# A change to a kernel

A Trainium2 kernel in raw Bass. Each change is traced through the code before it is run; then its result is given, and at the end why.

## The inputs

From the reference program:

~~~python
kernel_name = 'mk_gnn_ffn_d1_gnn_r8_3fff4c'
~~~

The reference program's inputs, by name, type and shape:

~~~text
x: float32 [12500, 256]
src: int32 [212500]
dst: int32 [212500]
edge_type_8: int32 [212500]
L0_gnn_weight: float32 [8, 256, 256]
L0_gnn_sl_w: float32 [256, 256]
L0_gnn_sl_b: float32 [256]
L0_ffn_W_fx: float32 [256, 512]
L0_ffn_b_fx: float32 [512]
L0_ffn_W_x: float32 [256, 512]
L0_ffn_b_x: float32 [512]
L0_ffn_W_slice: float32 [64, 64]
L0_ffn_b_slice: float32 [64]
L0_ffn_W_q: float32 [64, 64]
L0_ffn_W_k: float32 [64, 64]
L0_ffn_W_v: float32 [64, 64]
L0_ffn_W_out: float32 [512, 256]
L0_ffn_b_out: float32 [256]
L0_ffn_temperature: float32 [1, 8, 1, 1]
~~~

## The kernel

This version passes the check below. Parts that the changes do not touch are left out, as marked.

~~~python
from contextlib import ExitStack
import numpy as np
import concourse.bass as bass
from concourse import mybir
ALU = mybir.AluOpType
ACT = mybir.ActivationFunctionType
AX_X = mybir.AxisListType.X
F32 = mybir.dt.float32
BF16 = mybir.dt.bfloat16
I32 = mybir.dt.int32
U32 = mybir.dt.uint32
ENG = mybir.EngineType
P = 128
N, D, R, E = 12500, 256, 8, 212500
DH = D // P
EPS = 1e-5
TILES = -(-N // P)
NP = TILES * P
CPT = -(-E // N)
LOC = 12
CHUNKS = TILES * CPT
EP = CHUNKS * P
assert EP >= E
TPT = 7
TURNS = TILES // TPT
MC = TPT * CPT
RING = TPT * P
PLANES = DH * R
KEYS = R * LOC
KW = DH * KEYS
assert TURNS * TPT == TILES and MC <= P and KEYS <= P
PAD_TYPE = 64
BATCH = ((0, 5), (5, 9), (9, 13), (13, 17))
# ... lines 34 to 40 stand in the diff
MW = D + 1
H, C, G = 8, 64, 64
HG = H * G
ROW = HG + D
def heads(a):
    return a.rearrange("p (h g) -> p h g", h=H)
def per_head(a):
    return a.rearrange("p (h a) -> p h a", a=1).to_broadcast((P, H, G))
# ... lines 49 to 54 left out
def program(nc, x, src, dst, typ, w_rel, sl_w, sl_b, w_fx, b_fx, w_x, b_x, w_slice, b_slice,
            w_q, w_k, w_v, w_out, b_out, temp, out):
    table = nc.dram_tensor("table", (NP, D), F32, kind="Internal").ap()
    sums = nc.dram_tensor("sums", (MROWS, MP), F32, kind="Internal").ap()
    starts = nc.dram_tensor("starts", (CHUNKS,), I32, kind="Internal").ap()
    mid = nc.dram_tensor("mid", (NP, ROW), F32, kind="Internal").ap()
    with ExitStack() as whole:
        def sb(scope, name, shape, dt=F32):
            return scope.enter_context(nc.sbuf_tensor(name, shape, dt))
        def ps(scope, name, shape, dt=F32):
            return scope.enter_context(nc.psum_tensor(name, shape, dt))
        live = []
        def sem(name):
            live.append(nc.alloc_semaphore(name=name))
            return live[-1]
# ... lines 70 to 73 left out
        passed = nc.alloc_semaphore(name="passed")
        ident = sb(whole, "ident", [P, P])
        ones = sb(whole, "ones", [P, P])
        tok = sb(whole, "tok", [P, 4, D])
        tok_sum = sb(whole, "tok_sum", [P, 4])
# ... lines 79 to 84 stand in the diff
            start_row = sb(graph, "start_row", [1, CHUNKS], I32)
            flag = sb(graph, "flag", [1, 1], I32)
            bfull = sb(graph, "bfull", [P, HG])
            wxs = sb(graph, "wxs", [P, DH, HG])
# ... lines 89 to 99 stand in the diff
            sl = sb(scope, "o_sl", [P, KEPT, ROW])
            bo = sb(scope, "o_bo", [P, D])
            bo_in = sem("o_bo_in")
            sl_in = [sem(f"o_sl_in{k}") for k in range(KEPT)]
            with ExitStack() as inner:
                token_stage(nc, inner, sb, ps, sem, w_fx, b_fx, w_q, w_k, w_v, w_out, ident, tok, tok_sum, mix,
                            b_out, mid, bo, bo_in, sl, sl_in)
            with ExitStack() as inner:
# ... lines 108 to 114 stand in the diff
    stats = sb(scope, "p_stats", [P, TPT, 6])
    mv = sb(scope, "p_mv", [P, TPT, 2])
# ... lines 117 to 122 stand in the diff
    rows = sb(scope, "p_rows", [MC, 2, 4, 2, P])
    key = sb(scope, "p_key", [MC, 2, 2, P])
    place = sb(scope, "p_place", [MC, 2, P])
    junk = sb(scope, "p_junk", [MC, 2, P])
    ends = sb(scope, "p_ends", [MC, 3, TURNS])
# ... lines 128 to 143 left out
    p_cols = ps(scope, "pp_cols", [P, 2, 512])
    p_small = ps(scope, "pp_small", [P, 512])
    p_fold = ps(scope, "pp_fold", [P, 2, 512])
    const_ok = sem("const_ok")
    masks_ok = sem("masks_ok")
    lap_ok = sem("lap_ok")
    acc_ok = sem("acc_ok")
    ones_col = sem("ones_col")
# ... lines 152 to 155 left out
    x_in = [sem(f"x_in{b}") for b in range(XR)]
    stats_ok = sem("stats_ok")
    mv_ok = sem("mv_ok")
# ... lines 159 to 164 stand in the diff
    rows_ok = sem("rows_ok")
# ... lines 166 to 170 left out
    cols_ok = sem("cols_ok")
# ... lines 172 to 184 left out
    EDGE_TURNS = TURNS // 2
# ... lines 186 to 189 left out
    def edges(a, e, shift=0):
        n = 2 * MC * P
        return a[e * n + shift:(e + 1) * n + shift].rearrange("(e c p) -> c e p", e=2, p=P)
    with nc.Block() as block:
        @block.sync
        def _(sp):
# ... lines 196 to 247 left out
        def _(pool):
# ... lines 249 to 261 left out
            for n, ahead in enumerate((3, 0)):
                for k in range(1, TPT + (ahead > 0)):
                    if n * TPT + k > 1:
                        pool.wait_ge(lap_ok, n * TPT + k - 1)
                    nc.gpsimd.affine_select(out=most[:, n:n + 1], in_=most[:, n:n + 1], compare_op=ALU.is_gt,
                                            fill=float(P * k), base=k * CPT - ahead, pattern=[[0, 1]],
                                            channel_multiplier=-1).then_inc(lap_ok, 1)
            nc.gpsimd.iota(lap[:, 0, :], pattern=[[RING, TURNS]], base=0, channel_multiplier=0,
                           allow_small_or_imprecise_dtypes=True).then_inc(lap_ok, 1)
# ... lines 271 to 278 stand in the diff
                for h in range(DH):
                    dve.wait_ge(sl_ps, h + 1)
                    nc.vector.tensor_copy(slT[:, h, :], p_sl[:, h, 0:D]).then_inc(sl_ok, 1)
                dve.wait_ge(sl_ps, DH + 1)
                dve.wait_ge(sl_ok, DH)
                nc.vector.tensor_tensor(slT[:, :, :], slT[:, :, :], p_sl[:, 0:1, 0:D].to_broadcast((P, DH, D)), ALU.subtract).then_inc(sl_ok, 1)
            def edge_turn(e):
                b = e % 2
                dve.wait_ge(rows_ok, e + 1)
                if e >= 2:
                    dve.wait_ge(cols_ps, e - 1)
                start = rows[:, b, 0, :, 0:1]
                nc.vector.tensor_tensor(place[:, :, :], rows[:, b, 0, :, :], start.to_broadcast((MC, 2, P)), ALU.subtract).then_inc(loc_ok, 1)
                nc.vector.tensor_tensor(junk[:, :, :], rows[:, b, 0, :, :], rows[:, b, 3, :, :], ALU.subtract).then_inc(order_ok, 1)
                nc.vector.tensor_copy(ends[:, 1, 2 * e:2 * e + 2], rows[:, b, 0, :, 0])
                nc.vector.tensor_copy(ends[:, 2, 2 * e:2 * e + 2], rows[:, b, 0, :, P - 1]).then_inc(ends_ok, 1)
                dve.wait_ge(loc_ok, e + 1)
                nc.vector.scalar_tensor_tensor(out=key[:, b, :, :], in0=rows[:, b, 1, :, :], scalar=float(LOC), in1=place[:, :, :],
                                               op0=ALU.mult, op1=ALU.add).then_inc(key_ok, 1)
                dve.wait_ge(order_ok, e + 1)
                nc.vector.tensor_reduce(ends[:, 0, 2 * e:2 * e + 2], junk[:, :, :], AX_X, ALU.max).then_inc(ends_ok, 1)
            def judge():
                first, last = ends[:, 1, :], ends[:, 2, :]
# ... lines 302 to 319 left out
            def temperature():
# ... lines 321 to 325 left out
                nc.vector.tensor_scalar(rtmp[:, :], rtmp[:, :], -1.0, None, ALU.mult).then_inc(tmp_ok, 1)
            def fold(j):
# ... lines 328 to 330 left out
                if j == 2 * DH:
                    nc.vector.tensor_tensor(heads(bfull[:, :]), heads(p_fold[:, 0, :]), per_head(rtmp[:, :]), ALU.mult).then_inc(wx_ok, 1)
                elif j % 2 == 0:
                    nc.vector.tensor_copy(wxT[:, :, :], p_fold[0:C, :, :].rearrange("p a (b n) -> p (a b) n", n=P)).then_inc(wx_ok, 1)
# ... lines 335 to 356 stand in the diff
                if FOLD_AT <= i < FOLD_AT + DH:
                    h = i - FOLD_AT
                    if h == 0:
                        dve.wait_ge(rel_in, 16 * (DH + 1))
# ... lines 361 to 376 stand in the diff
            nc.vector.tensor_scalar(flag[:, :], p_small[0:1, 0:1], 0.5, None, ALU.is_gt).then_inc(flag_ok, 1)
            dve.wait_ge(flag_ok, 1)
            dve.wait_ge(rel_ok, DH)
            dve.wait_ge(hn_ok, TURNS)
        @block.scalar
        def _(act):
            def convert(e):
                b = e % 2
                act.wait_ge(raw_in, (e + 1) * 64)
                if e >= 2:
                    act.wait_ge(cols_ps, e - 1)
                    act.wait_ge(key_ok, e - 1)
                    act.wait_ge(ends_ok, 2 * e - 2)
                nc.scalar.activation(rows[:, b, :, :, :], raw[:, :, :, :], ACT.Copy).then_inc(rows_ok, 1)
            def columns(e):
                act.wait_ge(cols_ps, e + 1)
                nc.scalar.activation(srcs[:, 2 * e * MC:2 * (e + 1) * MC], p_cols[:, e % 2, 0:2 * MC], ACT.Copy)
                nc.scalar.activation(keys[:, 2 * e * MC:2 * (e + 1) * MC], p_cols[:, e % 2, 2 * MC:4 * MC], ACT.Copy).then_inc(cols_ok, 1)
            def deviation(i):
                act.wait_ge(var_ok, i + 1)
# ... lines 397 to 411 stand in the diff
            pe.wait_ge(sl_in, 16 * DH)
# ... lines 413 to 417 left out
            nc.tensor.matmul(p_sl[:, 0, 0:D], pick[:, :], slT[:, DH - 1, :], start=True, stop=True).then_inc(sl_ps, 1)
# ... lines 419 to 427 left out
            for j in range(2 * DH + 1):
# ... lines 429 to 431 left out
                for n in range(H):
# ... lines 433 to 437 left out
                    else:
                        e = nc.tensor.matmul(p_small[:, n * G:(n + 1) * G], wxT[:, n, :], ws[:, :], start=True, stop=True)
                e.then_inc(wx_ps, 1)
# ... lines 441 to 450 stand in the diff
    p_acc = ps(scope, "ap_acc", [P, 512])
    p_tok = ps(scope, "sp_tok", [P, 4, D])
    p_lg = ps(scope, "sp_lg", [P, HG])
# ... lines 454 to 459 left out
    deg = sb(scope, "s_deg", [P, 2])
# ... lines 461 to 473 stand in the diff
    one_idx = sb(scope, "g_idx", [P, 1], U32)
    row_idx = sb(scope, "g_row_idx", [P, 1], U32)
# ... lines 476 to 487 left out
    consts = sem("a_consts")
    idx_ok = sem("a_idx_ok")
    gathered = [sem(f"a_gathered{c}") for c in range(CPT)]
    built = sem("a_built")
    summed = sem("a_summed")
    added = sem("a_added")
    folded = sem("a_folded")
    cleared = sem("a_cleared")
# ... lines 496 to 522 left out
    deg_ok = sem("s_deg_ok")
# ... lines 524 to 531 stand in the diff
    xT_ok = sem("s_xT_ok")
    lg_ps = sem("s_lg_ps")
    lg_ok = sem("s_lg_ok")
    least_ok = sem("s_least_ok")
    ex_ok = sem("s_ex_ok")
    inv_ok = sem("s_inv_ok")
    sw_ok = sem("s_sw_ok")
    tok_ps = sem("s_tok_ps")
    swT_ps = sem("s_swT_ps")
    swT_ok = sem("s_swT_ok")
    sx_out = [sem(f"s_sx_out{k}") for k in range(TPT)]
    sum_ok = sem("s_sum_ok")
# ... lines 544 to 554 stand in the diff
    def slot(k):
        return slice(k * P, (k + 1) * P)
    def load_own(sp, i, k):
# ... lines 558 to 560 left out
        sp.dma_start(hrow[:, k, :], table[bass.ds(t * P, P), :]).then_inc(bs_in[k], 16)
    def store_slices(sp, i, k):
        t = i * TPT + k
        sp.wait_ge(swT_ok, t + 1)
        sp.sem_inc(passed, 1)
        sp.dma_start(mid[bass.ds(t * P, P), :], sx[:, k, :]).then_inc(sx_out[k], 16)
    def tile_dve(dve, i, k, n, general=False):
        t = i if general else i * TPT + k
        turn = i
# ... lines 570 to 581 left out
        if n == S_XS:
# ... lines 583 to 585 left out
            nc.vector.scalar_tensor_tensor(out=sx[:, k, HG:ROW], in0=m[:, 0:D] if general else p_acc[:, 0:D], scalar=deg[:, 1:2],
                                           in1=bs[:, k, :], op0=ALU.mult, op1=ALU.add).then_inc(xs_ok, 1)
        if n == S_STATS:
            dve.wait_ge(xs_ok, t + 1)
            nc.vector.bn_stats(stats[:, :], sx[:, k, HG:ROW]).then_inc(stats_ok, 1)
        if n == S_AGGR:
# ... lines 592 to 617 stand in the diff
        if n == S_SW:
            behind(dve, swT_ps, t)
            behind(dve, tok_ps, t)
# ... lines 621 to 635 stand in the diff
    def copy_hT(act, t):
# ... lines 637 to 654 stand in the diff
            copy_hT(act, t)
        if n == S_STD:
            deviation(act, t)
# ... lines 658 to 663 left out
    def tile_pe(pe, i, k, n, general=False):
        t = i if general else i * TPT + k
        if n == S_HT:
            pe.wait_ge(bs_in[k], i * 32 + 32)
            behind(pe, xT_ok, t if general else t - 1)
            behind(pe, own_ok, t)
            for h in range(DH):
                e = nc.tensor.transpose(p_x[:, h * P:(h + 1) * P], hrow[:, k, h * P:(h + 1) * P], ident[:, :])
            e.then_inc(hT_ps, 1)
        if n == S_OWN:
            pe.wait_ge(hT_ok, t + 1)
            for h in range(DH):
                e = nc.tensor.matmul(p_x[:, 0:D], hT[:, h, :], slT[:, h, :], start=(h == 0), stop=(h == DH - 1))
            e.then_inc(own_ps, 1)
        if n == S_XT:
            behind(pe, xT_ok, t)
            pe.wait_ge(own_ok, (t + 1 if general else min(t + 2, TILES)) if isinstance(t, int) else t + 1 if general else t + 2)
            pe.wait_ge(xn_ok, t + 1)
            for h in range(DH):
                e = nc.tensor.transpose(p_x[:, h * P:(h + 1) * P], xn[:, k, h * P:(h + 1) * P], ident[:, :])
            e.then_inc(xT_ps, 1)
        for h in range(DH):
# ... lines 686 to 692 stand in the diff
                    e.then_inc(lg_ps, 1)
        for j in range(4):
            if n == S_TOK:
                pe.wait_ge(sw_ok, t + 1)
                e = nc.tensor.matmul(p_tok[:, j, :], sw[:, j * P:(j + 1) * P], xn[:, k, :],
                                     start=(isinstance(t, int) and t == 0 and j % 2 == 0), stop=False, skip_group_check=True)
# ... lines 699 to 709 stand in the diff
        for back in range(BACK - 1, BACK + 3):
            turn, at = (i, k - back) if k >= back else (i - 1, k - back + TPT)
            if at < 0:
                turn, at = turn - 1, at + TPT
            if isinstance(turn, int) and (turn < 0 or turn >= TURNS):
                continue
            found.append((turn, at, (back - BACK) * CPT))
        return found
    ZPART = MROWS * MP // P // 2
    def general_pool(pool):
        pool.wait_ge(g_zeroed, 32)
        nc.gpsimd.iota(trash[:, :], pattern=[[0, 1]], base=TRASH, channel_multiplier=1,
# ... lines 722 to 728 stand in the diff
            pool.wait_ge(g_idx_ok, j + 1)
            pool.sem_inc(passed, 1)
            pool.indirect_dma_start(out=rows[:, 0, :], out_offset=None, in_=table,
                                    in_offset=bass.IndirectOffsetOnAxis(ap=one_idx[:, 0:1], axis=0)).then_inc(g_rows_in, 16)
            pool.wait_ge(g_wide_ok, j + 1)
            pool.sem_inc(passed, 1)
            pool.wait_ge(g_row_idx_ok, j + 1)
            pool.sem_inc(passed, 1)
# ... lines 737 to 741 left out
    def general_act(act):
        def turn(j, first, last):
            if not first:
                act.wait_ge(g_rows_in, j * 16)
                act.sem_inc(passed, 1)
            nc.scalar.activation(one_idx[:, 0:1], srcs[:, bass.ds(j, 1)], ACT.Copy).then_inc(g_idx_ok, 1)
# ... lines 748 to 750 left out
            nc.scalar.activation(gT[:, :, :], p_chunk[:, 1, 0:D].rearrange("p (h n) -> p h n", h=DH), ACT.Copy).then_inc(g_gT_ok, 1)
            act.wait_ge(g_comb_ps, j + 1)
# ... lines 753 to 771 stand in the diff
                dve.wait_ge(g_row_idx_ok, j)
                dve.wait_ge(g_mask_ok, j)
                dve.sem_inc(passed, 1)
# ... lines 775 to 801 left out
            for r in range(R):
# ... lines 803 to 809 left out
                nc.vector.scalar_tensor_tensor(out=msg[:, 0:D], in0=part(r), scalar=mask[:, r:r + 1],
                                               in1=msg[:, 0:D], op0=ALU.mult, op1=ALU.add).then_inc(g_msg_ok, 1)
        several(dve, CHUNKS, turn)
        def tile(t, first, last):
            for n in range(-CPT, STEPS):
                if n == S_SW and last:
                    dve.wait_ge(inv_ok, TILES)
                    nc.vector.tensor_scalar(inv[:, 0, :], inv[:, 0, :], real[:, 0:1], None, ALU.mult).then_inc(real_ok, 1)
                    dve.wait_ge(real_ok, 3)
# ... lines 819 to 825 stand in the diff
                pe.wait_ge(g_same_ok, j)
            nc.tensor.matmul(p_chunk[:, 0, 0:P], ones[:, :], diag[:, :], start=True, stop=True).then_inc(g_dst_ps, 1)
# ... lines 828 to 849 left out
    def general_sp(sp):
# ... lines 851 to 853 left out
        def chunk(j, first, last):
            if not first:
                sp.wait_ge(g_dt_ok, j)
                sp.sem_inc(passed, 1)
            for n, a in enumerate((dst, typ)):
                sp.dma_start(raw[:, n:n + 1], a[bass.ds(j * P, P)].rearrange("(p a) -> p a", a=1)).then_inc(g_raw_in, 16)
        several(sp, CHUNKS, chunk)
        sp.wait_ge(g_scattered, CHUNKS * 16)
        def turn(t, first, last):
# ... lines 863 to 865 left out
            sp.dma_start(m[:, :], sums[bass.ds(t * P, P), 0:MW]).then_inc(m_in, 16)
            sp.dma_start(bs[:, 0, :], x[bass.ds(t * P, P), :]).then_inc(bs_in[0], 16)
            sp.dma_start(hrow[:, 0, :], table[bass.ds(t * P, P), :]).then_inc(bs_in[0], 16)
            sp.wait_ge(swT_ok, t + 1)
            sp.sem_inc(passed, 1)
            sp.dma_start(mid[bass.ds(t * P, P), :], sx[:, 0, :]).then_inc(sx_out[0], 16)
        several(sp, TILES, turn)
        sp.wait_ge(sx_out[0], TILES * 16)
# ... lines 874 to 880 stand in the diff
                    for turn, at, off in beside(i, k):
                        if off == 2 * CPT:
                            store_slices(sp, turn, at)
                def turn(i, first, last):
                    for k in range(TPT):
# ... lines 886 to 893 stand in the diff
                general_sp(sp)
        @block.gpsimd
# ... lines 896 to 901 stand in the diff
                                    pattern=[[0, 1]], channel_multiplier=-1).then_inc(real_ok, 1)
            general = pool.value_load(flag[0:1, 0:1], min_val=0, max_val=1)
            with pool.If(general == 0):
# ... lines 905 to 912 stand in the diff
                                pool.sem_inc(passed, 1)
                            pool.indirect_dma_start(
                                out=rows[:, c, :], out_offset=None, in_=table,
                                in_offset=bass.IndirectOffsetOnAxis(ap=idx[:, k, c:c + 1], axis=0),
                            ).then_inc(gathered[c], 16)
                several(pool, TURNS, turn, 2)
            with pool.Else():
# ... lines 920 to 926 stand in the diff
                    p = i * TPT + k
                    behind(act, summed, (p - 4) * CPT)
                    nc.scalar.activation(idx[:, k, :], srcs[:, bass.ds(p * CPT, CPT)], ACT.Copy).then_inc(idx_ok, 1)
                def clear(i, k):
                    t = i * TPT + k
# ... lines 932 to 939 stand in the diff
                        for turn, at, off in work:
# ... lines 941 to 962 stand in the diff
                def build(i, k, n):
# ... lines 964 to 975 left out
                def add(q, c, at, first):
                    if not first:
                        dve.wait_ge(added, q)
                    dve.wait_ge(summed, q + 1)
                    a = acc[:, :, bass.ds(at, LOC)]
                    nc.vector.tensor_tensor(a, a, p_chunk[:, c % BANKS, 0:KW].rearrange("p (a l) -> p a l", l=LOC), ALU.add).then_inc(added, 1)
                for n in range(NB):
                    build(0, 0, n)
                def turn(i, first, last):
                    for k in range(TPT):
# ... lines 986 to 992 stand in the diff
                            dve.wait_ge(folded, i * 2)
                        for c in range(CPT):
                            q = p * CPT + c
                            _, at = nc.values_load_multi_w_load_instructions(
                                start_row[0:1, bass.ds(q, 1)], engines=(ENG.DVE,), min_val=0, max_val=RING - 1,
                                skip_runtime_bounds_check_because="the offsets lie inside the ring when the flag is clear")
                            for turn_, at_, off in work:
                                tile_dve(dve, turn_, at_, off + c)
                            add(q, c, at[0], first and k == 0 and c == 0)
                            for n, (c0, c1) in enumerate(BATCH):
# ... lines 1003 to 1012 stand in the diff
            nc.vector.tensor_copy(tok[:, :, :], p_tok[:, :, :]).then_inc(tok_ok, 1)
            dve.wait_ge(total_ps, 1)
            nc.vector.tensor_copy(tok_sum[:, :], p_x[:, 0:4]).then_inc(tok_ok, 1)
# ... lines 1016 to 1022 stand in the diff
                    p = i * TPT + k
                    q = p * CPT + c
                    for n, (c0, c1) in enumerate(BATCH):
                        if c == c0:
                            pe.wait_ge(built, p * NB + n + 1)
                    pe.wait_ge(gathered[c], p * 16 + 16)
                    back = BANKS if c >= BANKS else min(b for b in range(1, CPT) if (c - b) % CPT % BANKS == c % BANKS)
                    if not (first and k == 0 and c < BANKS):
                        pe.wait_ge(added, q - back + 1)
                    for h in range(DH):
                        e = nc.tensor.matmul(p_chunk[:, c % BANKS, h * KEYS:(h + 1) * KEYS], rows[:, c, h * P:(h + 1) * P],
                                             spot[:, c, :], start=True, stop=True)
                    e.then_inc(summed, 1)
                def messages(i, k, n):
                    t = i * TPT + k
                    if n == 0:
                        done = CPT * (t + BACK) - 3
                        pe.wait_ge(added, min(done, CHUNKS) if isinstance(done, int) else done)
                        if k == 0:
                            behind(pe, folded, i * 2)
                        behind(pe, xs_ok, t)
                    for a in range(n * PLANES // len(MSG), (n + 1) * PLANES // len(MSG)):
                        e = nc.tensor.matmul(p_acc[:, 0:MW], acc[:, a, slot(k)], w_sb[:, a // R, a % R, 0:MW],
# ... lines 1046 to 1066 stand in the diff
            for j in range(4):
                e = nc.tensor.matmul(p_x[:, j:j + 1], sw_sum[:, j * P:(j + 1) * P], ones[:, 0:1], start=True, stop=True)
            e.then_inc(total_ps, 1)
def token_stage(nc, scope, sb, ps, sem, w_fx, b_fx, w_q, w_k, w_v, w_out, ident, tok, tok_sum, mix,
# ... lines 1071 to 1093 left out
    def per_head(a):
        return a.rearrange("p (h a) -> p h a", a=1).to_broadcast((G, H, G))
    with nc.Block() as block:
        @block.sync
        def _(sp):
# ... lines 1099 to 1108 left out
        def _(dve):
# ... lines 1110 to 1144 left out
        def _(act):
# ... lines 1146 to 1148 left out
        def _(pe):
# ... lines 1150 to 1184 left out
def output_pass(nc, scope, sb, ps, sem, mid, out, mix, bo, bo_in, sl, sl_in):
# ... lines 1186 to 1192 left out
    with nc.Block() as block:
        @block.sync
        def _(sp):
# ... lines 1196 to 1201 left out
        def _(pool):
# ... lines 1203 to 1208 left out
        def _(pe):
# ... lines 1210 to 1218 left out
        def _(act):
# ... lines 1220 to 1225 left out
        def _(dve):
# ... lines 1227 to 1262 left out
~~~

## The check

Each version is built for the chip and then run in the instruction-level simulator with its race detector on. The run must end, and the outputs must be finite and agree with the reference within bounds. A version can fail by a data race, a semaphore race, a deadlock, NaN or inf, wrong values, a read of memory that it has not written, or a refusal by the build. The simulator fills memory that was never written with NaN and refuses most reads of bytes that still belong to an earlier tile.

## Change 1, to the kernel above

~~~diff
--- before.py
+++ after.py
@@ -34,7 +34,7 @@
 NB = len(BATCH)
 BANKS = 3
 BACK = 2
-TAIL = 4
+EARLY = 2
 MP = 261
 MROWS = NP + 2 * P
 TRASH = NP + P
@@ -79,6 +79,7 @@
         mix = sb(whole, "mix", [P, 4, D])
         with ExitStack() as graph:
             acc = sb(graph, "acc", [P, PLANES, RING + LOC])
+            idx = sb(graph, "a_idx", [P, TPT, CPT], U32)
             srcs = sb(graph, "srcs", [P, CHUNKS])
             keys = sb(graph, "keys", [P, CHUNKS])
             w_sb = sb(graph, "w_sb", [P, DH, R, MW])
@@ -89,11 +90,11 @@
             slT = sb(graph, "slT", [P, DH, D])
             with ExitStack() as scope:
                 prepare(nc, scope, sb, ps, sem, passed, x, src, dst, typ, w_rel, sl_w, sl_b, w_x, b_x, w_slice,
-                        b_slice, temp, table, starts, ident, ones, acc, srcs, keys, w_sb, start_row, flag,
+                        b_slice, temp, table, starts, ident, ones, acc, idx, srcs, keys, w_sb, start_row, flag,
                         bfull, wxs, slT)
             release()
             with ExitStack() as scope:
-                main_pass(nc, scope, sb, ps, sem, passed, x, dst, typ, table, sums, mid, ident, ones, acc,
+                main_pass(nc, scope, sb, ps, sem, passed, x, dst, typ, table, sums, mid, ident, ones, acc, idx,
                           srcs, keys, w_sb, start_row, flag, bfull, wxs, slT, tok, tok_sum)
             release()
         with ExitStack() as scope:
@@ -108,7 +109,7 @@
                 output_pass(nc, inner, sb, ps, sem, mid, out, mix, bo, bo_in, sl, sl_in)
 KEPT = 42
 def prepare(nc, scope, sb, ps, sem, passed, x, src, dst, typ, w_rel, sl_w, sl_b, w_x, b_x, w_slice, b_slice,
-            temp, table, starts, ident, ones, acc, srcs, keys, w_sb, start_row, flag, bfull, wxs, slT):
+            temp, table, starts, ident, ones, acc, idx, srcs, keys, w_sb, start_row, flag, bfull, wxs, slT):
     XR = 3
     x_t = sb(scope, "p_x", [P, XR, TPT, D])
     hn = sb(scope, "p_hn", [P, 2, TPT, D])
@@ -117,6 +118,7 @@
     var = sb(scope, "p_var", [P, TPT])
     std = sb(scope, "p_std", [P, TPT])
     rstd = sb(scope, "p_rstd", [P, TPT])
+    shift = sb(scope, "p_shift", [P, TPT])
     slw = sb(scope, "p_slw", [P, DH, D])
     pick = sb(scope, "p_pick", [P, P])
     raw = sb(scope, "p_raw", [MC, 4, 2, P], I32)
@@ -159,6 +161,7 @@
     var_ok = sem("var_ok")
     std_ok = sem("std_ok")
     rstd_ok = sem("rstd_ok")
+    shift_ok = sem("shift_ok")
     hn_ok = sem("hn_ok")
     table_out = [sem(f"table_out{b}") for b in range(2)]
     raw_in = sem("raw_in")
@@ -271,8 +274,7 @@
             pool.wait_ge(lap_ok, 2 * TPT)
             nc.gpsimd.tensor_scalar(lap[:, 1, :], lap[:, 0, :], most[:, 0:1], float(-P), ALU.add, ALU.add)
             nc.gpsimd.tensor_scalar(lap[:, 2, :], lap[:, 0, :], most[:, 1:2], float(3 * P - LOC + 1), ALU.add, ALU.add).then_inc(lap_ok, 1)
-            nc.gpsimd.memset(acc[:, :, :], 0.0).then_inc(acc_ok, 1)
-            pool.wait_ge(acc_ok, 1)
+            pool.wait_ge(lap_ok, 2 * TPT + 1)
         @block.vector
         def _(dve):
             def own_weights():
@@ -335,22 +337,18 @@
                 else:
                     nc.vector.tensor_tensor(heads(wxs[:, h, :]), heads(p_small[:, :]), per_head(rtmp[:, :]), ALU.mult).then_inc(wx_ok, 1)
             for i in range(TURNS):
-                if i:
-                    dve.wait_ge(hn_ok, i)
                 dve.wait_ge(x_in[i % XR], (i // XR + 1) * 16)
                 for k in range(TPT):
                     e = nc.vector.bn_stats(stats[:, k, :], x_t[:, i % XR, k, :])
                 e.then_inc(stats_ok, 1)
-                if i == 1:
-                    own_weights()
-                if i < EDGE_TURNS:
-                    edge_turn(i)
                 dve.wait_ge(stats_ok, i + 1)
                 for k in range(TPT):
                     e = nc.vector.bn_aggr(mv[:, k, :], stats[:, k, :])
                 e.then_inc(mv_ok, 1)
                 dve.wait_ge(mv_ok, i + 1)
                 nc.vector.tensor_scalar(var[:, :], mv[:, :, 1], EPS, None, ALU.add).then_inc(var_ok, 1)
+                if i == 1:
+                    own_weights()
                 if i == EDGE_TURNS:
                     judge()
                     temperature()
@@ -361,16 +359,14 @@
                         dve.wait_ge(ones_col, 2)
                     nc.vector.tensor_tensor(w_sb[:, h, :, 0:D], w_sb[:, h, :, 0:D], w_last[:, :, :], ALU.subtract).then_inc(rel_ok, 1)
                 dve.wait_ge(std_ok, i + 1)
+                if i:
+                    dve.wait_ge(hn_ok, i)
                 nc.vector.reciprocal(rstd[:, :], std[:, :]).then_inc(rstd_ok, 1)
                 dve.wait_ge(rstd_ok, i + 1)
-                if i >= 2:
-                    dve.wait_ge(table_out[i % 2], (i // 2) * 16)
-                if i == 0:
-                    dve.wait_ge(ones_col, 2)
-                for k in range(TPT):
-                    e = nc.vector.tensor_scalar(hn[:, i % 2, k, 0:D - 1], x_t[:, i % XR, k, 0:D - 1], mv[:, k, 0:1], rstd[:, k:k + 1],
-                                                ALU.subtract, ALU.mult)
-                e.then_inc(hn_ok, 1)
+                nc.vector.scalar_tensor_tensor(out=shift[:, :], in0=mv[:, :, 0], scalar=-1.0, in1=rstd[:, :],
+                                               op0=ALU.mult, op1=ALU.mult).then_inc(shift_ok, 1)
+                if i < EDGE_TURNS:
+                    edge_turn(i)
                 if FOLD_AT <= i <= FOLD_AT + 2 * DH:
                     fold(i - FOLD_AT)
             dve.wait_ge(bad_ps, 1)
@@ -397,15 +393,40 @@
                 if i:
                     act.wait_ge(rstd_ok, i)
                 nc.scalar.activation(std[:, :], var[:, :], ACT.Sqrt).then_inc(std_ok, 1)
-            convert(0)
-            deviation(0)
+            def centred(i):
+                act.wait_ge(shift_ok, i + 1)
+                if i == 0:
+                    act.wait_ge(ones_col, 2)
+                if i >= 2:
+                    act.wait_ge(table_out[i % 2], (i // 2) * 16)
+                for k in range(TPT):
+                    e = nc.scalar.activation(hn[:, i % 2, k, 0:D - 1], x_t[:, i % XR, k, 0:D - 1], ACT.Identity,
+                                             bias=shift[:, k:k + 1], scale=rstd[:, k:k + 1])
+                e.then_inc(hn_ok, 1)
+            def clear(a):
+                if a == 0:
+                    act.wait_ge(const_ok, 1)
+                nc.scalar.activation(acc[:, a, 0:RING].rearrange("p (b n) -> p b n", n=P),
+                                     ones[:, :].rearrange("p (b n) -> p b n", b=1).to_broadcast((P, TPT, P)),
+                                     ACT.Copy, scale=0.0).then_inc(acc_ok, 1)
+                if a == PLANES - 1:
+                    nc.scalar.activation(acc[:, :, RING:RING + LOC],
+                                         ones[:, 0:LOC].rearrange("p (b n) -> p b n", b=1).to_broadcast((P, PLANES, LOC)),
+                                         ACT.Copy, scale=0.0).then_inc(acc_ok, 1)
             for i in range(TURNS):
-                if i + 1 < EDGE_TURNS:
-                    convert(i + 1)
-                if i + 1 < TURNS:
-                    deviation(i + 1)
+                if i < EDGE_TURNS:
+                    convert(i)
+                deviation(i)
+                centred(i)
                 if i < EDGE_TURNS:
                     columns(i)
+                    if i == 0:
+                        nc.scalar.activation(idx[:, 0:EARLY, :], p_cols[:, 0, 0:EARLY * CPT].rearrange("p (k c) -> p k c", c=CPT),
+                                             ACT.Copy).then_inc(cols_ok, 1)
+                for a in range(i * PLANES // TURNS, (i + 1) * PLANES // TURNS):
+                    clear(a)
+            act.wait_ge(cols_ok, EDGE_TURNS + 1)
+            act.wait_ge(acc_ok, PLANES + 1)
         @block.tensor
         def _(pe):
             pe.wait_ge(masks_ok, 2)
@@ -441,10 +462,9 @@
             pe.wait_ge(wx_ok, 2 * DH)
             pe.wait_ge(bad_rowed, 1)
             nc.tensor.matmul(p_small[0:1, 0:1], bad_row[:, :], ones[0:MC, 0:1], start=True, stop=True).then_inc(bad_ps, 1)
-def main_pass(nc, scope, sb, ps, sem, passed, x, dst, typ, table, sums, mid, ident, ones, acc,
+def main_pass(nc, scope, sb, ps, sem, passed, x, dst, typ, table, sums, mid, ident, ones, acc, idx,
               srcs, keys, w_sb, start_row, flag, bfull, wxs, slT, tok, tok_sum):
     rows = sb(scope, "a_rows", [P, CPT, D])
-    idx = sb(scope, "a_idx", [P, TPT, CPT], U32)
     spot = sb(scope, "a_spot", [P, CPT, KEYS])
     count = sb(scope, "a_count", [P, P])
     p_chunk = ps(scope, "ap_chunk", [P, BANKS, 512])
@@ -461,13 +481,14 @@
     sx = sb(scope, "s_sx", [P, TPT, ROW])
     stats = sb(scope, "s_stats", [P, 6])
     mv = sb(scope, "s_mv", [P, 2])
-    dev = sb(scope, "s_dev", [P, 3])
+    dev = sb(scope, "s_dev", [P, 2])
+    eps = sb(scope, "s_eps", [P, 1])
     xn = sb(scope, "s_xn", [P, TPT, D])
     xT = sb(scope, "s_xT", [P, DH, P])
     lg = sb(scope, "s_lg", [P, HG])
-    least = sb(scope, "s_least", [P, H])
+    least = sb(scope, "s_least", [P, 2, H])
     ex = sb(scope, "s_ex", [P, HG])
-    tot = sb(scope, "s_tot", [P, H])
+    tot = sb(scope, "s_tot", [P, 2, H])
     inv = sb(scope, "s_inv", [P, 2, H])
     sw = sb(scope, "s_sw", [P, HG])
     sw_sum = sb(scope, "s_sw_sum", [P, HG])
@@ -524,8 +545,7 @@
     xs_ok = sem("s_xs_ok")
     stats_ok = sem("s_stats_ok")
     mv_ok = sem("s_mv_ok")
-    var_ok = sem("s_var_ok")
-    std_ok = sem("s_std_ok")
+    log_ok = sem("s_log_ok")
     rstd_ok = sem("s_rstd_ok")
     xn_ok = sem("s_xn_ok")
     xT_ps = sem("s_xT_ps")
@@ -544,11 +564,21 @@
     total_ps = sem("s_total_ps")
     tok_ok = sem("s_tok_ok")
     S_HT, S_HTC, S_OWN, S_OWNADD = 10 - CPT, 11 - CPT, 13 - CPT, 14 - CPT
-    S_DEG, S_XS, S_STATS, S_AGGR, S_VAR, S_STD, S_RSTD, S_XN = 14, 15, 16, 17, 18, 19, 21, 22
+    S_DEG, S_XS, S_STATS, S_AGGR, S_STD, S_XN = 14, 15, 16, 17, 18, 22
     S_XT, S_XTC, S_LG, S_ADD, S_MIN, S_EXP = 23, 24, 26, 28, 29, 30
     S_INV, S_REAL, S_SW, S_SUM, S_TOK, S_SWT, S_SWTC, S_OUT = 35, 36, 37, 39, 43, 47, 48, 50
     STEPS = 3 * CPT
     MSG = (1, 4, 7, 11)
+    last_lg = rows[:, 0:2, :].rearrange("p a d -> p (a d)")
+    last_ex = rows[:, 2:4, :].rearrange("p a d -> p (a d)")
+    def softmax_in(t, general):
+        if not general and isinstance(t, int) and t == TILES - 1:
+            return last_lg, least[:, 1, :], last_ex, tot[:, 1, :]
+        return lg[:, :], least[:, 0, :], ex[:, :], tot[:, 0, :]
+    def ends(t, general):
+        return not general and isinstance(t, int) and t >= TILES - 4
+    def turned(t, general):
+        return p_chunk[:, t % BANKS, :] if ends(t, general) else p_lg[:, :]
     def behind(eng, semaphore, count):
         if not (isinstance(count, int) and count <= 0):
             eng.wait_ge(semaphore, count)
@@ -592,26 +622,24 @@
             dve.wait_ge(stats_ok, t + 1)
             dve.sem_inc(passed, 1)
             nc.vector.bn_aggr(mv[:, :], stats[:, :]).then_inc(mv_ok, 1)
-        if n == S_VAR:
-            dve.wait_ge(mv_ok, t + 1)
-            nc.vector.tensor_scalar(dev[:, 0:1], mv[:, 1:2], EPS, None, ALU.add).then_inc(var_ok, 1)
-        if n == S_RSTD:
-            dve.wait_ge(std_ok, t + 1)
-            nc.vector.reciprocal(dev[:, 2:3], dev[:, 1:2]).then_inc(rstd_ok, 1)
         if n == S_XN:
             behind(dve, tok_ps, t if general else t - TPT + 1)
             dve.wait_ge(rstd_ok, t + 1)
-            nc.vector.tensor_scalar(xn[:, k, :], sx[:, k, HG:ROW], mv[:, 0:1], dev[:, 2:3], ALU.subtract, ALU.mult).then_inc(xn_ok, 1)
+            nc.vector.tensor_scalar(xn[:, k, :], sx[:, k, HG:ROW], mv[:, 0:1], dev[:, 1:2], ALU.subtract, ALU.mult).then_inc(xn_ok, 1)
         if n == S_ADD:
-            behind(dve, ex_ok, t)
+            if ends(t, general) and t == TILES - 1:
+                dve.wait_ge(summed, CHUNKS)
+            else:
+                behind(dve, ex_ok, t)
             dve.wait_ge(lg_ps, t + 1)
-            nc.vector.tensor_tensor(lg[:, :], p_lg[:, :], bfull[:, :], ALU.add).then_inc(lg_ok, 1)
+            nc.vector.tensor_tensor(softmax_in(t, general)[0], p_lg[:, :], bfull[:, :], ALU.add).then_inc(lg_ok, 1)
         if n == S_MIN:
             dve.wait_ge(lg_ok, t + 1)
-            nc.vector.tensor_reduce(least[:, :], heads(lg[:, :]), AX_X, ALU.min).then_inc(least_ok, 1)
+            from_lg, to_least, _, _ = softmax_in(t, general)
+            nc.vector.tensor_reduce(to_least, heads(from_lg), AX_X, ALU.min).then_inc(least_ok, 1)
         if n == S_INV:
             dve.wait_ge(ex_ok, t + 1)
-            nc.vector.reciprocal(inv[:, 0, :], tot[:, :]).then_inc(inv_ok, 1)
+            nc.vector.reciprocal(inv[:, 0, :], softmax_in(t, general)[3]).then_inc(inv_ok, 1)
         if n == S_REAL and not general and isinstance(t, int) and t == TILES - 1:
             dve.wait_ge(inv_ok, t + 1)
             nc.vector.tensor_scalar(inv[:, 0, :], inv[:, 0, :], real[:, 0:1], None, ALU.mult).then_inc(real_ok, 1)
@@ -621,15 +649,17 @@
             dve.wait_ge(inv_ok, t + 1)
             if not general and isinstance(t, int) and t == TILES - 1:
                 dve.wait_ge(real_ok, 3)
-            nc.vector.tensor_tensor(heads(sw[:, :]), heads(ex[:, :]), per_head(inv[:, 0, :]), ALU.mult).then_inc(sw_ok, 1)
+            nc.vector.tensor_tensor(heads(sw[:, :]), heads(softmax_in(t, general)[2]), per_head(inv[:, 0, :]), ALU.mult).then_inc(sw_ok, 1)
         if n == S_SUM:
             dve.wait_ge(sum_ok, t + 1)
             dve.wait_ge(sw_ok, t + 1)
             nc.vector.tensor_tensor(sw_sum[:, :], sw_sum[:, :], sw[:, :], ALU.add).then_inc(sum_ok, 1)
     def deviation(act, t):
-        act.wait_ge(var_ok, t + 1)
-        behind(act, rstd_ok, t)
-        nc.scalar.activation(dev[:, 1:2], dev[:, 0:1], ACT.Sqrt).then_inc(std_ok, 1)
+        act.wait_ge(mv_ok, t + 1)
+        nc.scalar.activation(dev[:, 0:1], mv[:, 1:2], ACT.Ln, bias=eps[:, 0:1]).then_inc(log_ok, 1)
+        act.wait_ge(log_ok, t + 1)
+        behind(act, xn_ok, t)
+        nc.scalar.activation(dev[:, 1:2], dev[:, 0:1], ACT.Exp, scale=-0.5).then_inc(rstd_ok, 1)
     def copy_xT(act, t):
         act.wait_ge(xT_ps, t + 1)
         nc.scalar.activation(xT[:, :, :], p_x[:, 0:D].rearrange("p (h n) -> p h n", h=DH), ACT.Copy).then_inc(xT_ok, 1)
@@ -637,18 +667,20 @@
         act.wait_ge(hT_ps, t + 1)
         behind(act, own_ps, t)
         nc.scalar.activation(hT[:, :, :], p_x[:, 0:D].rearrange("p (h n) -> p h n", h=DH), ACT.Copy).then_inc(hT_ok, 1)
-    def exponentials(act, t):
+    def exponentials(act, t, general=False):
         act.wait_ge(least_ok, t + 1)
-        behind(act, sw_ok, t)
+        if not (ends(t, general) and t == TILES - 1):
+            behind(act, sw_ok, t)
+        from_lg, from_least, to_ex, to_tot = softmax_in(t, general)
         for h in range(H):
-            e = nc.scalar.activation(ex[:, h * G:(h + 1) * G], lg[:, h * G:(h + 1) * G], ACT.Exp, scale=-1.0,
-                                     bias=least[:, h:h + 1], accum_out=tot[:, h:h + 1])
+            e = nc.scalar.activation(to_ex[:, h * G:(h + 1) * G], from_lg[:, h * G:(h + 1) * G], ACT.Exp, scale=-1.0,
+                                     bias=from_least[:, h:h + 1], accum_out=to_tot[:, h:h + 1])
         e.then_inc(ex_ok, 1)
     def copy_swT(act, i, k, general=False):
         t = i if general else i * TPT + k
         act.wait_ge(swT_ps, t + 1)
         behind(act, sx_out[k], i * 16)
-        nc.scalar.activation(sx[:, k, 0:HG], p_lg[:, :], ACT.Copy).then_inc(swT_ok, 1)
+        nc.scalar.activation(sx[:, k, 0:HG], turned(t, general), ACT.Copy).then_inc(swT_ok, 1)
     def tile_act(act, i, k, n):
         t = i * TPT + k
         if n == S_HTC:
@@ -686,7 +718,10 @@
             if n == S_LG:
                 if h == 0:
                     behind(pe, lg_ok, t)
-                    behind(pe, swT_ok, t if general else t - 1)
+                    if ends(t, general):
+                        pe.wait_ge(swT_ok, TILES - 4)
+                    else:
+                        behind(pe, swT_ok, t if general else t - 1)
                     pe.wait_ge(xT_ok, t + 1)
                 e = nc.tensor.matmul(p_lg[:, :], xT[:, h, :], wxs[:, h, :], start=(h == 0), stop=(h == DH - 1))
                 if h == DH - 1:
@@ -699,11 +734,15 @@
                 if j == 3:
                     e.then_inc(tok_ps, 1)
         if n == S_SWT:
-            if not general:
-                pe.wait_ge(lg_ok, min(t + 2, TILES) if isinstance(t, int) else t + 2)
+            if ends(t, general):
+                pe.wait_ge(sw_ok, t + 1)
+                pe.wait_ge(added, CHUNKS)
+                pe.wait_ge(swT_ok, t + 1 - BANKS)
+            elif not general:
+                pe.wait_ge(lg_ok, t + 2)
                 behind(pe, swT_ok, t)
             for j in range(4):
-                e = nc.tensor.transpose(p_lg[:, j * P:(j + 1) * P], sw[:, j * P:(j + 1) * P], ident[:, :])
+                e = nc.tensor.transpose(turned(t, general)[:, j * P:(j + 1) * P], sw[:, j * P:(j + 1) * P], ident[:, :])
             e.then_inc(swT_ps, 1)
     def beside(i, k):
         found = []
@@ -722,7 +761,7 @@
                        allow_small_or_imprecise_dtypes=True).then_inc(consts, 1)
         nc.gpsimd.memset(wide[:, :], 0.0).then_inc(consts, 1)
         nc.gpsimd.memset(below[:, :], 1.0).then_inc(consts, 1)
-        pool.wait_ge(consts, 4)
+        pool.wait_ge(consts, 5)
         nc.gpsimd.affine_select(out=below[:, :], in_=below[:, :], compare_op=ALU.is_gt, fill=0.0, base=0,
                                 pattern=[[-1, P]], channel_multiplier=1).then_inc(consts, 1)
         def turn(j, first, last):
@@ -753,19 +792,19 @@
             if not first:
                 act.wait_ge(g_scattered, j * 16)
             nc.scalar.activation(wide[:, 0:MW], p_lg[:, 0:MW], ACT.Copy).then_inc(g_wide_ok, 1)
-        act.wait_ge(consts, 5)
+        act.wait_ge(consts, 6)
         several(act, CHUNKS, turn)
         def tile(t, first, last):
             copy_hT(act, t)
             deviation(act, t)
             copy_xT(act, t)
-            exponentials(act, t)
+            exponentials(act, t, True)
             copy_swT(act, t, 0, True)
         several(act, TILES, tile)
     def part(r):
         return p_acc[:, 0:D] if r % 2 == 0 else p_chunk[:, 2, 0:D]
     def general_dve(dve):
-        dve.wait_ge(consts, 5)
+        dve.wait_ge(consts, 6)
         nc.vector.memset(msg[:, D:MW], 1.0).then_inc(g_before_ok, 1)
         def turn(j, first, last):
             if not first:
@@ -819,7 +858,7 @@
                 tile_dve(dve, t, 0, n, True)
         several(dve, TILES, tile)
     def general_pe(pe):
-        pe.wait_ge(consts, 5)
+        pe.wait_ge(consts, 6)
         def turn(j, first, last):
             pe.wait_ge(g_diag_ok, j + 1)
             if not first:
@@ -874,7 +913,7 @@
     with nc.Block() as block:
         @block.sync
         def _(sp):
-            sp.wait_ge(consts, 1)
+            sp.wait_ge(consts, 2)
             general = sp.value_load(flag[0:1, 0:1], min_val=0, max_val=1)
             with sp.If(general == 0):
                 def period(i, k):
@@ -886,8 +925,8 @@
                         load_own(sp, i, k)
                         period(i, k)
                 several(sp, TURNS, turn, 2)
-                for k in range(TAIL):
-                    period(TURNS, k)
+                for t in range(TILES - 4, TILES):
+                    store_slices(sp, *divmod(t, TPT))
                 for k in range(TPT):
                     sp.wait_ge(sx_out[k], 16 * TURNS)
             with sp.Else():
@@ -896,6 +935,7 @@
         def _(pool):
             nc.gpsimd.iota(count[:, :], pattern=[[1, P]], base=0, channel_multiplier=0,
                            allow_small_or_imprecise_dtypes=True).then_inc(consts, 1)
+            nc.gpsimd.memset(eps[:, :], EPS).then_inc(consts, 1)
             nc.gpsimd.memset(real[:, :], 1.0).then_inc(real_ok, 1)
             pool.wait_ge(real_ok, 1)
             nc.gpsimd.affine_select(out=real[:, :], in_=real[:, :], compare_op=ALU.is_gt, fill=0.0, base=N - (TILES - 1) * P,
@@ -905,8 +945,9 @@
                 def turn(i, first, last):
                     for k in range(TPT):
                         p = i * TPT + k
-                        pool.wait_ge(idx_ok, p + 1)
-                        pool.sem_inc(passed, 1)
+                        if not (first and k < EARLY):
+                            pool.wait_ge(idx_ok, p + 1 - EARLY)
+                            pool.sem_inc(passed, 1)
                         for c in range(CPT):
                             if not (first and k == 0):
                                 pool.wait_ge(summed, (p - 1) * CPT + c + 1)
@@ -920,7 +961,8 @@
                 general_pool(pool)
         @block.scalar
         def _(act):
-            act.wait_ge(consts, 1)
+            act.wait_ge(consts, 2)
+            nc.scalar.preload_act_table_set("natural_log_exp_and_others")
             general = act.value_load(flag[0:1, 0:1], min_val=0, max_val=1)
             with act.If(general == 0):
                 def lists(i, k):
@@ -932,8 +974,6 @@
                     act.wait_ge(msg_ok, t + 1)
                     act.wait_ge(deg_ok, t * 2 + 1)
                     nc.scalar.activation(acc[:, :, slot(k)], acc[:, :, slot(k)], ACT.Copy, scale=0.0).then_inc(cleared, 1)
-                for k in range(2):
-                    lists(0, k)
                 def period(i, k):
                     work = beside(i, k)
                     for c in range(CPT):
@@ -941,22 +981,35 @@
                             tile_act(act, turn, at, off + c)
                         if c == S_XS + 1:
                             for turn, at, off in work:
-                                if off == 0:
+                                if off == 0 and not (isinstance(turn, int) and turn == TURNS - 1):
                                     clear(turn, at)
                 def turn(i, first, last):
                     for k in range(TPT):
-                        if not (last and k >= TPT - 2):
-                            lists(i + (k + 2) // TPT, (k + 2) % TPT)
+                        if not (last and k >= TPT - EARLY):
+                            lists(i + (k + EARLY) // TPT, (k + EARLY) % TPT)
                         period(i, k)
                 several(act, TURNS, turn, 2)
-                for k in range(TAIL):
-                    period(TURNS, k)
+                a, b, c, d = range(TILES - 4, TILES)
+                deviation(act, b)
+                copy_xT(act, b)
+                copy_hT(act, d)
+                deviation(act, c)
+                copy_swT(act, *divmod(a, TPT))
+                exponentials(act, b)
+                copy_xT(act, c)
+                deviation(act, d)
+                copy_xT(act, d)
+                exponentials(act, c)
+                copy_swT(act, *divmod(b, TPT))
+                exponentials(act, d)
+                copy_swT(act, *divmod(c, TPT))
+                copy_swT(act, *divmod(d, TPT))
             with act.Else():
                 general_act(act)
         @block.vector
         def _(dve):
             nc.vector.memset(sw_sum[:, :], 0.0).then_inc(sum_ok, 1)
-            dve.wait_ge(consts, 1)
+            dve.wait_ge(consts, 2)
             dve.wait_ge(real_ok, 2)
             general = dve.value_load(flag[0:1, 0:1], min_val=0, max_val=1)
             with dve.If(general == 0):
@@ -986,7 +1039,7 @@
                         p = i * TPT + k
                         work = beside(i, k)
                         ahead = not (last and k == TPT - 1)
-                        behind(dve, cleared, p - 4)
+                        behind(dve, cleared, min(p - 4, TILES - TPT) if last else p - 4)
                         if k == 1 and not first:
                             dve.wait_ge(added, p * CPT)
                             wrap(i)
@@ -1003,10 +1056,26 @@
                                 if ahead and c == c1 - 1:
                                     build(i + (k + 1) // TPT, (k + 1) % TPT, n)
                 several(dve, TURNS, turn, 2)
-                for k in range(TAIL):
-                    for c in range(CPT):
-                        for turn_, at_, off in beside(TURNS, k):
-                            tile_dve(dve, turn_, at_, off + c)
+                def steps(t, *names):
+                    for n in names:
+                        tile_dve(dve, t // TPT, t % TPT, n)
+                a, b, c, d = range(TILES - 4, TILES)
+                steps(b, S_AGGR)
+                steps(a, S_INV, S_SW)
+                steps(b, S_XN)
+                steps(a, S_SUM)
+                steps(c, S_DEG, S_XS, S_STATS, S_AGGR)
+                steps(b, S_ADD, S_MIN)
+                steps(c, S_XN)
+                steps(d, S_OWNADD)
+                steps(b, S_INV, S_SW, S_SUM)
+                steps(d, S_DEG, S_XS, S_STATS, S_AGGR)
+                steps(c, S_ADD)
+                steps(d, S_XN)
+                steps(c, S_MIN)
+                steps(d, S_ADD, S_MIN)
+                steps(c, S_INV, S_SW, S_SUM)
+                steps(d, S_INV, S_REAL, S_SW, S_SUM)
             with dve.Else():
                 general_dve(dve)
             dve.wait_ge(tok_ps, TILES)
@@ -1016,7 +1085,7 @@
             dve.wait_ge(tok_ok, 2)
         @block.tensor
         def _(pe):
-            pe.wait_ge(consts, 1)
+            pe.wait_ge(consts, 2)
             general = pe.value_load(flag[0:1, 0:1], min_val=0, max_val=1)
             with pe.If(general == 0):
                 def chunk(i, k, c, first):
@@ -1046,21 +1115,44 @@
                                              start=(a == 0), stop=(a == PLANES - 1))
                     if n == len(MSG) - 1:
                         e.then_inc(msg_ok, 1)
-                def period(i, k, chunks, first):
+                def period(i, k, first):
                     work = beside(i, k)
                     for c in range(CPT):
-                        if chunks:
-                            chunk(i, k, c, first)
+                        chunk(i, k, c, first)
                         for turn_, at_, off in work:
                             if off == 0 and c in MSG:
                                 messages(turn_, at_, MSG.index(c))
                             tile_pe(pe, turn_, at_, off + c)
                 def turn(i, first, last):
                     for k in range(TPT):
-                        period(i, k, True, first)
+                        period(i, k, first)
                 several(pe, TURNS, turn, 2)
-                for k in range(TAIL):
-                    period(TURNS, k, False, False)
+                def steps(t, *names):
+                    for n in names:
+                        tile_pe(pe, t // TPT, t % TPT, n)
+                a, b, c, d = range(TILES - 4, TILES)
+                messages(*divmod(c, TPT), 0)
+                messages(*divmod(c, TPT), 1)
+                steps(b, S_XT)
+                messages(*divmod(c, TPT), 2)
+                steps(d, S_HT)
+                messages(*divmod(c, TPT), 3)
+                steps(b, S_LG)
+                steps(a, S_SWT)
+                steps(d, S_OWN)
+                messages(*divmod(d, TPT), 0)
+                messages(*divmod(d, TPT), 1)
+                messages(*divmod(d, TPT), 2)
+                steps(c, S_XT)
+                messages(*divmod(d, TPT), 3)
+                steps(c, S_LG)
+                steps(a, S_TOK)
+                steps(d, S_XT)
+                steps(b, S_TOK)
+                steps(d, S_LG)
+                steps(b, S_SWT)
+                steps(c, S_TOK, S_SWT)
+                steps(d, S_TOK, S_SWT)
             with pe.Else():
                 general_pe(pe)
             pe.wait_ge(sum_ok, TILES + 1)
~~~

### Trace

1. Hunks in diff order.
   - Constants: `TAIL` goes and `EARLY = 2` comes.
   - `idx` moves from `main_pass` to the graph scope and is passed to both stages.
   - `prepare` gains `shift` and `shift_ok`. Pool's memset of `acc` goes and its last wait becomes `lap_ok` 2*TPT+1.
   - DVE loop: `own_weights` and `edge_turn` move, the `hn_ok` wait moves, and `shift` replaces the write of `hn`.
   - ACT loop: `centred` writes `hn`, `clear` zeroes `acc`, and an extra read of `p_cols` fills `idx`.
   - `main_pass`: `eps`, two-slot `least` and `tot`, `log_ok`, the helpers `softmax_in`, `ends` and `turned`, and Ln/Exp in place of Sqrt and reciprocal.
   - PE waits at `S_LG` and `S_SWT` change. `consts` counts rise by one.
   - The four tail periods become hand-ordered lists on PE, ACT and DVE; SP only stores the last four tiles.

2. Constants. TILES = ceil(12500/128) = 98, TURNS = 14, CPT = ceil(212500/12500) = 17, EDGE_TURNS = 7, PLANES = 16, MC = 119, RING = 896.

3. Pool's `lap_ok`: the two passes give 7 + 6, the iota makes 14 = 2*TPT, and the last `tensor_scalar` makes 15. The wait of 2*TPT+1 = 15 is met.

4. Does `clear` cover `acc`? Ranges `i*16//14` to `(i+1)*16//14` cover planes 0 to 15 once, and plane 15 also clears the LOC columns. That gives 17 increments, matching `PLANES + 1`. Which `const_ok` increment belongs to `ones` is in left-out lines.

5. Does `prepare` hang in the new ACT order? ACT runs convert(0), deviation(0), centred(0), and then columns(0) blocks on `cols_ps` 1. PE may first need `own_weights`. DVE reaches it in turn 1 after `x_in`, stats, aggr and var, before the waits on `std_ok` 2 and `hn_ok` 1. Nothing printed on that path needs columns(0). It closes on the new position of `own_weights`.

6. `hn`, `rstd`, `shift`: `reciprocal` of turn i waits `hn_ok` i, incremented by the last activation of centred(i-1), so `rstd` and `shift` are free. `centred` waits `shift_ok` i+1, which follows `rstd_ok` i+1. `mv` is overwritten by the next bn_aggr on the same queue after `shift` read it; the Trainium skill gives VectorE a strict FIFO, and a `stats_ok` wait on a later bn_stats lies between.

7. The extra `cols_ok` increment: columns(0) gives 1 and the `idx` copy gives 2, so a PE wait on `cols_ok` could now pass one early. Bank 0 is rewritten at e=2, which needs keys of edge_turn(2), and that waits `rows_ok` 3 from convert(2), queued on ACT after the `idx` copy. For e=3, convert(3) likewise follows columns(1). The data chain holds the order; the exact PE waits are left out. The final wait EDGE_TURNS + 1 = 8 matches 7 + 1.

8. `idx` in the main pass: tiles 0 and 1 come from `prepare`; `lists` starts at p = 2, so tile p has count p-1 = `p + 1 - EARLY`. `consts`: iota and eps make 2; trash, wide and below make 5; the select makes 6. Each printed wait matches.

9. Which steps does the peeled last turn run? In period (13, 6), p = 97, `beside` takes `back` from 1 to 4 with offset (back-2)*17:
   - back 1: tile 96, steps -17 to -1.
   - back 2: tile 95, steps 0 to 16.
   - back 3: tile 94, steps 17 to 33.
   - back 4: tile 93, steps 34 to 50.
   
   The tail therefore starts with a = 94 lacking only step 35 onward, and b = 95 lacking step 17 onward. The lists agree: DVE starts with `steps(b, S_AGGR)` and `steps(a, S_INV, S_SW)`, and PE has no `S_LG` for a. So the `S_LG` of tile 94 runs inside period (13, 6).

10. Is the wait at that `S_LG` satisfiable? `S_LG` is 26, so tile 94 reaches it at c = 26 - 17 = 9. `ends(94, False)` tests `t >= TILES - 4`, that is 94 >= 94, which is true for an integer t. The line is `pe.wait_ge(swT_ok, TILES - 4)`, so PE waits for 94. `swT_ok` rises once per tile, in `copy_swT`, as `store_slices` confirms with `swT_ok, t + 1`. A count of 94 needs tiles 0 to 93 copied.

11. Where is tile 93 transposed? `S_SWT` is 47, at offset 34, so c = 13 of the same period on the same PE queue. `copy_swT` for 93 starts with `act.wait_ge(swT_ps, 94)`, incremented only by that transpose. PE at c = 9 waits for ACT, and ACT waits for PE's c = 13. The old line asked for `t - 1` = 93, that is tile 92, whose S_SWT falls in the period p = 96. The new count is one too high for tile 94; for b, c and d, issued after the loop, 94 is right.

12. Could t be symbolic there, so `ends` is false? `several` is left out. The change itself relies on an integer last turn: DVE evaluates `min(p - 4, TILES - TPT) if last`, and ACT skips clears only when `isinstance(turn, int) and turn == TURNS - 1`, matching the 91 clears DVE then waits for. With i = 13 an integer, t = 94 is an integer. Could PE pull the transpose ahead? The Trainium skill says matmuls stay in program order and only LDWEIGHTS is pulled ahead, so no.

13. Other tail places, briefly. Tile 97 reuses `rows[:, 0:4]` for its softmax after `summed, CHUNKS`, when every chunk matmul is done. The tail transposes use `p_chunk` banks 94%3=1, 95%3=2, 96%3=0 and 97%3=1, behind `added, CHUNKS`; tile 97 also waits `swT_ok` 95, the copy of 94. `deviation` reuses `dev[:, 1:2]` behind `xn_ok`. Those close, though they lie past the block.

14. Weighing: the cycle at tile 94 is met on every schedule once the last turn is reached, before the new tail. Only the left-out form of `several` leaves doubt. The forecast is a deadlock: PE at `S_LG` of tile 94 waits for `swT_ok` 94, which its own later transpose must enable.

Verdict before the run: it deadlocks (chance of passing: 8 in 100).

### Result

The version deadlocked.

~~~text
DeadlockException: Deadlock detected!
simulate(): machine quiescent with 5 timeline(s) still parked — deadlock:
  Core 0: ACT waits for PE, PE waits for ACT.
  The program has branches, so an instruction said to be still to come may never run.
  Core 0: ACT is stuck at I-5007 (EventSemaphore, just before kernel.py:669): s_hT_ps (Sem154) is 96 and must be >= 97. PE I-15875 (Matmult, kernel.py:703) would add 1, but comes 12 instructions after I-15856, where PE is stuck; 4 more instructions would add to it.
  Core 0: PE is stuck at I-15856 (EventSemaphore, just before kernel.py:726): s_swT_ok (Sem175) is 93 and must be >= 94. ACT I-5021 (Activation, kernel.py:683) would add 1, but comes 12 instructions after I-5007, where ACT is stuck; 7 more instructions would add to it.
  Core 0: SP is stuck at I-1349 (EventSemaphore, just before kernel.py:596): s_swT_ok (Sem175) is 93 and must be >= 94. ACT I-5021 (Activation, kernel.py:683) would add 1, but comes 12 instructions after I-5007, where ACT is stuck; 7 more instructions would add to it.
  Core 0: DVE is stuck at I-18723 (FusedRegOps, just before kernel.py:1034): a_summed (Sem121) is 1659 and must be >= 1660. PE I-15870 (Matmult, kernel.py:1102) would add 1, but comes 9 instructions after I-15856, where PE is stuck; 6 more instructions would add to it.
  ... the rest is left out
~~~

## Trying a fix

Steps 10 and 11 found this: PE's line shows `s_swT_ok` at 93, wanting 94, at `S_LG` of tile 94. Only that tile's count is too high: it needs `t - 1` = 93, while tiles 95 to 97 rightly need 94. The message is cut.

~~~diff
--- before.py
+++ after.py
@@ -720,5 +720,5 @@
                     behind(pe, lg_ok, t)
                     if ends(t, general):
-                        pe.wait_ge(swT_ok, TILES - 4)
+                        pe.wait_ge(swT_ok, min(t - 1, TILES - 4))
                     else:
                         behind(pe, swT_ok, t if general else t - 1)
~~~

The count becomes 93 for tile 94 and stays 94 for tiles 95 to 97. Tile 92's copy precedes tile 94's logits, and tile 93's copy still guards `p_lg` before tile 95. The hand-ordered tail now runs for the first time; its printed waits on PE, ACT and DVE close on paper. Left-out lines of `S_DEG`, and the race detector over `p_chunk` and `rows` reuse, are the remaining risk. A pass is likely. Chance of passing: 86 in 100.

The patched version passed the check.

The pass confirms that 93 for tile 94 frees the last turn and that the hand-ordered tail ends with accepted values in the simulator; the patched version was not run on a chip. The patch cures the fault: it restores the old count for tile 94, keeps 94 for tiles 95 to 97, and gives up no part of the change. No other printed wait needs the same mend. The tail's hunks were not tested one by one.

## Why change 1 failed

The rule comes from the code: a queue must not wait for a count that depends on its own later instruction. Before the change, `behind(pe, swT_ok, t if general else t - 1)` protected tile 94, because the copy it asked for belongs to the period before. A chip would hang too: the Trainium skill, on debugging hangs, names unsatisfiable semaphore waits, and on TensorE keeps matmuls in program order.

The trace in hindsight. Steps 9 to 12 decided it. Step 11's "ACT waits for PE's c = 13" is false as the place where ACT parks: the message has ACT at `copy_hT` of tile 96, waiting for PE's `S_HT` at c = 10; the `swT_ps` wait is later on that queue. Step 9's "lacking only step 35 onward" should be 34 onward, since its own range ends at 33; no step is named 34. Steps 4, 5, 7 and 12 leaned on left-out lines. The message settles step 12: the stuck PE wait wants 94, so t was an integer. The run reached the last turn, so steps 3 and 5 hold as to hanging. The tail of step 13 was not reached in the failing version; the patched version's pass covers it in the simulator only.

To carry over. When a software-pipelined loop's last iterations are peeled and waits switch to a tail constant, check each tile for whether its wait still issues inside the loop, ahead of the same queue's instruction that leads to the awaited count.
